# A change to a kernel

A Trainium2 kernel in raw Bass. Each change is traced through the code before it is run; then its result is given, and at the end why.

## The inputs

From the reference program:

~~~python
kernel_name = 'mk_gnn_preln_d1_gnn_r32_4f10e0'
_drawn_inputs = setup_inputs
def setup_inputs(seed: int=0):
    np.random.seed(seed)
    _w = jnp.asarray
    def _rec_inputs():
        import jax
        import jax.numpy as jnp
        _gk = jax.random.key(seed)
        x = -0.0003713 + 1 * jax.random.normal(jax.random.fold_in(_gk, 1), (50000, 256), jnp.float32)
        src = jax.random.randint(jax.random.fold_in(_gk, 2), (50000,), 0, 50000, jnp.int32)
        dst = jnp.minimum((50000 * jax.random.uniform(jax.random.fold_in(_gk, 3), (50000,)) ** 2.0).astype(jnp.int32), 49999)
        _o = jnp.argsort(dst, stable=True)
        src = src[_o]
        dst = dst[_o]
        edge_type_7 = jax.random.randint(jax.random.fold_in(_gk, 12), (50000,), 0, 7, jnp.int32)
        return (x, src, dst, edge_type_7)
    x, src, dst, edge_type_7 = _rec_inputs()
    def _L0_gnn_setup():
        import jax, jax.numpy as jnp
        import numpy as np
        N = 50000
        E = 350000
        IN_C = 256
        OUT_C = 256
        N_EDGE_TYPE = 7
        key = jax.random.key(seed)
        k1, k2, k3, k4 = jax.random.split(key, 4)
        x = jax.random.normal(k1, (N, IN_C), dtype=jnp.float32)
        edge_index = jax.random.randint(k2, (2, E), 0, N, dtype=jnp.int64)
        edge_type = jax.random.randint(k3, (E,), 0, N_EDGE_TYPE, dtype=jnp.int64)
        avg_degree = 7
        std = np.sqrt(2.0 / float(avg_degree * IN_C + avg_degree * OUT_C))
        a = np.sqrt(3.0) * std
        weights = jax.random.uniform(k4, (N_EDGE_TYPE * IN_C, OUT_C), dtype=jnp.float32, minval=-a, maxval=a)
        return {'x': x, 'edge_index': edge_index, 'edge_type': edge_type, 'weights': weights}
    _L0_gnn_all = _L0_gnn_setup()
    _L0_gnn_in = {k: v for k, v in _L0_gnn_all.items() if k in ('weights',)}
    del _L0_gnn_all
    return {'x': x, 'src': src, 'dst': dst, 'edge_type_7': edge_type_7, 'L0_gnn_weights': _L0_gnn_in['weights']}
def setup_inputs(seed=0):
    import zlib
    import numpy as np
    out = dict(_drawn_inputs(seed))
    spreads = {}
    factors = {}
    for name, (base, spread) in spreads.items():
        noise = np.random.default_rng([zlib.crc32(name.encode()), seed]).standard_normal(out[name].shape)
        drawn = base * np.exp(spread * noise) if base else spread * noise
        out[name] = jnp.asarray(drawn.astype(out[name].dtype))
    for name, factor in factors.items():
        out[name] = (out[name] * factor).astype(out[name].dtype)
    return out
~~~

## The kernel

This version passes the check below. Parts that the changes do not touch are left out, as marked.

~~~python
from contextlib import ExitStack
import concourse.bass as bass
from concourse import mybir
ALU = mybir.AluOpType
ACT = mybir.ActivationFunctionType
AX = mybir.AxisListType
F32 = mybir.dt.float32
F16 = mybir.dt.float16
I32 = mybir.dt.int32
P = 128
EPS = 1e-5
U = 4
R = 2 * U
AHEAD = 3
RS = 6
GROUPS = 4
WIN_P, WIN_R = 92, 2
WIN = WIN_P * WIN_R
ROW = 260
SENT = 65535
MASKED = 1024
def gnn_kernel(nc, x, src, dst, etype, weights, out):
    N, D = x.shape
    E = src.shape[0]
    T = weights.shape[0] // D
    KB = D // P
    EP = 125
    TILES = E // EP
    TG = TILES // GROUPS
    CH = (TG * EP + T * (P - 1)) // P
    NCH = GROUPS * CH
    SUP = 4 * P
    NS = -(-N // SUP)
    NB = 4 * NS
    LASTP = (N - (NS - 1) * SUP) // 4
    RB = TG // U
    CB = CH // U
    assert E == EP * TILES and TILES % (4 * U) == 0 and TG % U == 0 and CH % U == 0 and 2 * CH <= 512 and NB <= 512
    assert CB == RB + 1 and CH % R == 0 and (CB - AHEAD - 1) % 2 == 0 and NS % RS == 2 and E < SENT and N < SENT and T <= 8 and LASTP * 4 == N - (NS - 1) * SUP
    y_dram = nc.dram_tensor("y_by_position", (E + WIN, ROW), F32, kind="Internal").ap()
    with ExitStack() as ctx:
        def sb(name, shape, dt):
            return ctx.enter_context(nc.sbuf_tensor(name, shape, dt))
        def pb(name, shape, dt=F32):
            return ctx.enter_context(nc.psum_tensor(name, shape, dt))
        def sem(name):
            return ctx.enter_context(nc.semaphore(name))
        iota_b = sb("iota_b", [P, NB], F16)
        iota_f = sb("iota_f", [P, P], F32)
        rowidx = sb("rowidx", [P, WIN_R], F32)
        ones16 = sb("ones16", [P, P], F16)
        onesf = sb("onesf", [P, TILES], F32)
        zeros16 = sb("zeros16", [P, 512], F16)
# ... lines 54 to 59 left out
        W = sb("W", [P, KB, T, D], F32)
# ... lines 61 to 71 left out
        YW = RS * 4 * WIN_R * ROW
# ... lines 73 to 94 left out
        GW = 512
# ... lines 96 to 108 left out
        HT = 2 * U
# ... lines 110 to 120 left out
        XG, H, YB = R * D, 4 * D, R * ROW
        rows = sb("rows", [P, max(XG + 2 * H + YB, RS * 4 * D)], F32)
        xg = rows[:, 0:XG].rearrange("p (k c) -> p k c", k=R)
        h = rows[:, XG:XG + H].rearrange("p (k c) -> p k c", k=4)
        hT = rows[:, XG + H:XG + 2 * H].rearrange("p (k c) -> p k c", k=4)
        yb = rows[:, XG + 2 * H:XG + 2 * H + YB].rearrange("p (k c) -> p k c", k=R)
        xs = rows[:, 0:RS * 4 * D].rearrange("p (k c) -> p k c", k=RS)
        gidx = sb("gidx", [P, R], I32)
        sidx = sb("sidx", [P, R], I32)
        st = sb("st", [P, R, 6], F32)
        mv = sb("mv", [P, R, 2], F32)
        nm = sb("nm", [P, R], F32)
        sd = sb("sd", [P, R], F32)
        rstd = sb("rstd", [P, R], F32)
        ob = sb("ob", [P, 2, 4 * D], F32)
        ge = sb("ge", [P, 2, 4, WIN_R], F32)
        keym = sb("keym", [P, 2, 4, WIN_R], F16)
        key_i = sb("key_i", [P, 2, 2, 4, WIN_R], I32)
        local = sb("local", [P, 2, 4, WIN_R], F32)
        krow = sb("krow", [P, 2, 4 * WIN], F16)
        cnt = sb("cnt", [P, 2, 4 * WIN_R], F32)
        wgt = sb("wgt", [P, 2, 4 * WIN_R], F32)
        junkc = sb("junkc", [P, 8, WIN], F16)
        sel = sb("sel", [P, 2, 8, P], F32)
        pP = pb("pP", [P, 512])
        pM = pb("pM", [P, 512])
        pT = [pb(f"pT{n}", [P, 512]) for n in range(2)]
        pY = [pb(f"pY{n}", [P, 512]) for n in range(2)]
        pK = pb("pK", [P, 2, 512])
        pS = [*pY, *pT]
        s_load = sem("s_load")
        s_w = sem("s_w")
        s_const = sem("s_const")
        s_zrow = sem("s_zrow")
        s_zst = sem("s_zst")
        s_init = sem("s_init")
        s_hoh = sem("s_hoh")
        s_hmm = sem("s_hmm")
        s_set = sem("s_set")
        s_hrow = sem("s_hrow")
        s_rowcnt = sem("s_rowcnt")
# ... lines 162 to 180 left out
        s_st = sem("s_st")
        s_mv = sem("s_mv")
        s_nm = sem("s_nm")
        s_sd = sem("s_sd")
        s_rstd = sem("s_rstd")
        s_h = sem("s_h")
        s_tp = sem("s_tp")
        s_hT = sem("s_hT")
        s_y = sem("s_y")
        s_yb = sem("s_yb")
        s_win = [sem(f"s_win{n}") for n in range(RS)]
        s_key = sem("s_key")
        s_kbc = sem("s_kbc")
        s_krow = sem("s_krow")
        s_krowh = sem("s_krowh")
        s_cnt = sem("s_cnt")
        s_wgt = sem("s_wgt")
        s_inv = sem("s_inv")
        s_sel = sem("s_sel")
        s_sum = sem("s_sum")
        s_fin = sem("s_fin")
        s_finv = sem("s_finv")
        s_oin = sem("s_oin")
        s_ostep = sem("s_ostep")
        s_oout = sem("s_oout")
        s_out = [sem(f"s_out{n}") for n in range(2)]
        block = ctx.enter_context(nc.Block())
        CONSTS = 9
        INITS = 10
        ADDV = (3,)
        ADDP = [w for w in range(4) if w not in ADDV]
        NA = 4 - len(ADDV)
        KEYS = 4
        LOADS = 80
        TABS = 6
        FIRST, MIDDLE, LAST = 1, 2, 3
        def schedule(eng, turn):
            NONE = (0, False, None, None, None)
            LONE = (CB - AHEAD - 1) // 2
            def plain(m, perm=MIDDLE):
                return [(m, True, perm, None, None), (m + 1, True, MIDDLE, None, None)]
            def seam(g, more):
                q = g * CB + 2 * LONE
                m = g * RB + 2 * RB
                first = (m, False, LAST, g + 1, None)
                turn(q, [first, (m, True, None, None, g + 1) if more else NONE])
                turn(q + 2, plain(m + 1, FIRST) if more else [NONE, NONE], tabs=g + 1)
            turn(0, plain(RB + AHEAD), first=True)
            with eng.Fori(1, LONE) as i:
# ... lines 230 to 239 left out
        def _(sp):
            sp.dma_start(src_i[0:EP, :], src.rearrange("(p j) -> p j", j=TILES)).then_inc(s_load, 16)
            sp.dma_start(typ_i[0:EP, :], etype.rearrange("(p j) -> p j", j=TILES)).then_inc(s_load, 16)
            sp.dma_start(dst_i[0:EP, :], dst.rearrange("(p j) -> p j", j=TILES)).then_inc(s_load, 16)
            wv = weights.rearrange("(t b p) n -> b p t n", b=KB, p=P)
            for b in range(KB):
                sp.dma_start(W[:, b, :, :], wv[b]).then_inc(s_w, 16)
            sp.wait_ge(s_zrow, 1)
            sp.dma_start(y_dram[E:E + WIN, :].rearrange("(p r) c -> p (r c)", r=WIN_R),
                         zrow[0:WIN_P, :]).then_inc(s_zst, 16)
            sp.wait_ge(s_zst, 16)
            for k in range(R):
                sp.wait_ge(s_sc[k], 16 * NCH // R)
            def load(s, j, first, parts=P):
                _, starts = nc.values_load_multi_w_load_instructions(
                    bstart_i[0:1, bass.ds(s * 4, 4)], engines=[mybir.EngineType.SP], min_val=0, max_val=E)
                if not first:
                    sp.wait_ge(s_fin, (s - RS + 1) * NA)
                    sp.wait_ge(s_finv, (s - RS + 1) * len(ADDV))
                sp.dma_start(xs[0:parts, j, :],
                             x[bass.ds(s * SUP, 4 * parts), :].rearrange("(p w) c -> p (w c)", w=4)
                             ).then_inc(s_win[j], 16)
                for w in range(4):
                    sp.dma_start(yw[0:WIN_P, j, w, :],
                                 y_dram[bass.ds(starts[w], WIN), :].rearrange("(p r) c -> p (r c)", r=WIN_R)
                                 ).then_inc(s_win[j], 16)
            for j in range(RS):
                load(j, j, True)
            with sp.Fori(1, NS // RS) as t:
                for j in range(RS):
                    load(t * RS + j, j, False)
            load(NS - 2, 0, False)
            load(NS - 1, 1, False, LASTP)
        def add_edge(pool, bk, e):
            steps = [0]
            def step(ins):
                steps[0] += 1
                ins.then_inc(s_ostep, 1)
                pool.wait_ge(s_ostep, steps[0])
# ... lines 279 to 286 left out
            while n > 1:
                n //= 2
                step(pool.tensor_tensor(oeq[:, 0:n], oeq[:, 0:n], oeq[:, n:2 * n], ALU.add))
            step(pool.partition_all_reduce(ocnt[:, 0:1], oeq[:, 0:1], P, bass.bass_isa.ReduceOp.add))
            step(pool.tensor_tensor(ocnt[:, 1:2], ocnt[:, 0:1], minus1[:, :], ALU.pow))
            step(pool.tensor_scalar(orow[0:1, 0:D], orow[0:1, 0:D], ocnt[0:1, 1:2], None, ALU.mult))
            node = nc.s_assert_within((bk // 4) * SUP + bk % 4 + (key % P) * 4, 0, N - 1)
            pool.dma_start(out[bass.ds(node, 1), :], orow[0:1, 0:D], accum_op=ALU.add).then_inc(s_oout, 16)
            pool.wait_ge(s_oout, 16)
            for s in (s_oin, s_ostep, s_oout):
                pool.sem_clear(s)
            pool.dma_reset()
        @block.gpsimd
        def _(pool):
            small = dict(allow_small_or_imprecise_dtypes=True)
            pool.iota(iota_b[:, :], [[1, NB]], base=0, channel_multiplier=0, **small).then_inc(s_const, 1)
            pool.iota(iota_f[:, :], [[1, P]], base=0, channel_multiplier=0, **small).then_inc(s_const, 1)
            pool.iota(rowidx[:, :], [[1, WIN_R]], base=0, channel_multiplier=WIN_R, **small).then_inc(s_const, 1)
            pool.wait_ge(s_init, INITS)
            for t, ones, pattern, base, mult, op in (
                    (before16, ones16, [[1, P]], 0, -1, ALU.is_gt),
                    (notbefore16, ones16, [[-1, P]], 0, 1, ALU.is_ge),
                    (beforef, onesf, [[1, P]], 0, -1, ALU.is_gt),
                    (ident16, ones16, [[1, P]], 0, -1, ALU.is_equal),
                    (identf, onesf, [[1, P]], 0, -1, ALU.is_equal)):
                pool.affine_select(out=t[:, :], in_=ones[:, 0:P], pattern=pattern, compare_op=op, fill=0.0,
                                   base=base, channel_multiplier=mult).then_inc(s_const, 1)
            pool.memset(epsc[:, :], EPS).then_inc(s_const, 1)
            last_node = pool.to_reg(N - 1)
            last_edge = pool.to_reg(E - 1)
            done = pool.alloc_register("chunk_count")
            ahead = pool.alloc_register("gathered_count")
            pool.reg_mov(done, 0)
            pool.reg_mov(ahead, R)
            def gather(k, n, used=False):
                pool.wait_ge(s_start, 1)
                pool.wait_ge(s_gidx, n)
                if used:
                    pool.wait_ge(s_h, done)
                pool.indirect_dma_start(xg[:, k, :], None, x, bass.IndirectOffsetOnAxis(ap=gidx[:, k:k + 1], axis=0),
                                        bounds_check=last_node, oob_is_err=False).then_inc(s_gat[k], 16)
            def scatter(k):
                pool.wait_ge(s_start, 1)
                pool.wait_ge(s_sidx, done)
                pool.wait_ge(s_keys, done)
                pool.wait_ge(s_yb, done)
                pool.indirect_dma_start(y_dram[:, :], bass.IndirectOffsetOnAxis(ap=sidx[:, k:k + 1], axis=0),
                                        yb[:, k, :], None, bounds_check=last_edge, oob_is_err=False
                                        ).then_inc(s_sc[k], 16)
            for k in range(R):
# ... lines 337 to 346 left out
            for n in range(2):
                pool.wait_ge(s_out[n], 16 * NS // 2)
            for k in range(R):
                pool.wait_ge(s_sc[k], 16 * NCH // R)
            most = pool.value_load(big_i[0:1, 0:1], min_val=0, max_val=E)
            with pool.If(most > WIN):
                with pool.Fori(0, NB) as bk:
                    size = pool.value_load(bcnt_i[0:1, bass.ds(bk, 1)], min_val=0, max_val=E)
                    start = pool.value_load(bstart_i[0:1, bass.ds(bk, 1)], min_val=0, max_val=E)
                    end = pool.value_load(bend_i[0:1, bass.ds(bk, 1)], min_val=0, max_val=E)
                    with pool.If(size > WIN):
                        with pool.Fori(start, end) as e:
                            add_edge(pool, bk, e)
                        pool.nop()
                    pool.nop()
                pool.nop()
            pool.nop()
        @block.vector
        def _(v):
            for t, val in ((ones16, 1.0), (onesf, 1.0), (zeros16, 0.0), (xg, 0.0), (gidx, 0), (sidx, 0),
                           (yb, 0.0)):
                v.memset(t[:], val).then_inc(s_init, 1)
            v.memset(bucket_f[:, TILES:TILES + 1], 0.0).then_inc(s_init, 1)
            v.memset(zrow[:, :], 0.0).then_inc(s_zrow, 1)
            v.memset(gkey[:, :], -1.0).then_inc(s_init, 1)
            v.memset(minus1[:, :], -1.0).then_inc(s_init, 1)
            steps = [0]
            def link(ins):
                steps[0] += 1
                ins.then_inc(s_set, 1)
                v.wait_ge(s_set, steps[0])
            v.wait_ge(s_load, 48)
            S, Dn, Ty = src_i[0:EP, :], dst_i[0:EP, :], typ_i[0:EP, :]
            A, B, C, F = (t[0:EP, :] for t in t_i)
            link(v.tensor_scalar(A, S, 9, 2, ALU.arith_shift_right, ALU.logical_shift_left))
            link(v.tensor_scalar(B, S, 3, None, ALU.bitwise_and))
            link(v.tensor_tensor(C, A, B, ALU.bitwise_or))
            link(v.tensor_copy(bucket_f[0:EP, 0:TILES], C))
            link(v.tensor_copy(sub_f[0:EP, :], B))
# ... lines 386 to 388 left out
            link(v.tensor_tensor(is_sub[0:EP, :, :], sub_f[0:EP, :].unsqueeze(2).to_broadcast([EP, TILES, 4]),
                                 iota_f[0:EP, 0:4].unsqueeze(1).to_broadcast([EP, TILES, 4]), ALU.is_equal))
            def count(i, first=False):
                for n in range(2):
                    if not first:
                        v.wait_ge(s_hmm, i * 2 + n - 1)
                    v.tensor_tensor(ohs[0:EP, n, :, :], iota_b[0:EP, 0:NS].unsqueeze(1).to_broadcast([EP, HT, NS]),
                                    super_h[0:EP, bass.ds((i * 2 + n) * HT, HT)].unsqueeze(2)
                                    .to_broadcast([EP, HT, NS]), ALU.is_equal).then_inc(s_hoh, 1)
            count(0, True)
            with v.Fori(1, TILES // (2 * HT)) as i:
                count(i)
            v.wait_ge(s_hmm, TILES // HT)
            v.tensor_copy(hist[0:NS, :], pP[0:NS, 0:4]).then_inc(s_hrow, 1)
            link(v.tensor_scalar(A, S, 2, P - 1, ALU.arith_shift_right, ALU.bitwise_and))
            link(v.tensor_scalar(B, Ty, 7, None, ALU.logical_shift_left))
            link(v.tensor_tensor(C, A, B, ALU.bitwise_or))
            link(v.tensor_scalar(typ_f[0:EP, :], bucket_f[0:EP, 0:TILES], 1024.0, None, ALU.mult))
            v.wait_ge(s_init, INITS)
            link(v.tensor_tensor(gkey[0:EP, 0:TILES], typ_f[0:EP, :], C, ALU.add))
            link(v.tensor_scalar(bkey[:, :], iota_b[:, :], 1024.0, None, ALU.mult))
            link(v.tensor_scalar(A, Dn, SENT, 5, ALU.bitwise_xor, ALU.logical_shift_left))
            link(v.tensor_scalar(B, C, 31, None, ALU.bitwise_and))
# ... lines 412 to 419 left out
            for t in range(T):
                for g in range(GROUPS):
                    c = slice(g * TG, (g + 1) * TG)
                    v.tensor_tensor_scan(run_type[0:EP, t, c], onesf[0:EP, 0:TG], is_type[0:EP, t, c], 0.0,
                                         ALU.mult, ALU.add).then_inc(s_set, 1)
            steps[0] += T * GROUPS
            v.wait_ge(s_set, steps[0])
# ... lines 427 to 430 left out
            NTG = T * GROUPS
# ... lines 432 to 435 left out
            for g in range(GROUPS):
                link(v.tensor_tensor_scan(cend[:, g, :], onesf[:, 0:T], nch[:, g, :], 0.0, ALU.mult, ALU.add))
            link(v.tensor_tensor(nch[:, :, :], cend[:, :, :], nch[:, :, :], ALU.subtract))
            link(v.scalar_tensor_tensor(slotbase[0:EP, :, :], nch[0:EP, :, :].rearrange("p g t -> p t g"), float(P),
                                        tot[0:EP, 1, :].rearrange("p (t g) -> p t g", g=GROUPS), ALU.mult, ALU.add))
            for t in range(T):
                v.tensor_tensor(run_type[0:EP, t, :].rearrange("p (g j) -> p g j", g=GROUPS),
# ... lines 443 to 446 left out
            v.wait_ge(s_set, steps[0])
            link(v.tensor_tensor(run_type[0:EP, :, :], run_type[0:EP, :, :], is_type[0:EP, :, :], ALU.mult))
            link(v.tensor_reduce(typ_f[0:EP, :], run_type[0:EP, :, :].rearrange("p t j -> p j t"), AX.X, ALU.add))
            link(v.tensor_scalar(A, typ_f[0:EP, :], -1.0, None, ALU.add))
# ... lines 451 to 471 left out
            link(v.tensor_copy(big_i[:, :], big[:, :]))
            v.tensor_tensor(blen[:, :], bcnt[:, :], bfit[:, :], ALU.mult).then_inc(s_start, 1)
            v.wait_ge(s_start, 1)
            def rank_hot(n, k, first=False):
                if not first:
                    v.wait_ge(s_run, n - U + 1)
                v.tensor_scalar(oh[0:EP, k, :], iota_b[0:EP, :], bucket_f[0:EP, bass.ds(n, 1)], None,
                                ALU.is_equal).then_inc(s_oh, 1)
            def rank_read(n, k):
                v.wait_ge(s_pre, n + 1)
                v.tensor_tensor_reduce(junk[0:EP, :], oh[0:EP, k, :], pP[0:EP, 0:NB], 1.0, 0.0, ALU.mult, ALU.add,
                                       pos4[0:EP, k:k + 1]).then_inc(s_rank, 1)
            def rank_pieces(m):
                v.wait_ge(s_rank, m * U + U)
                c = bass.ds(m * U, U)
                v.scalar_tensor_tensor(pos_key[0:EP, c], pos4[0:EP, :], -32.0, pos_key[0:EP, c], ALU.mult, ALU.add
                                       ).then_inc(s_small, 1)
            def perm_hot(n, k, first):
                if not first:
                    v.wait_ge(s_perm, n - U + 1)
                v.tensor_scalar(ohhi[0:EP, k, :], iota_b[0:EP, 0:CH], slot_hi[0:EP, bass.ds(n, 1)], None,
                                ALU.is_equal).then_inc(s_hi, 1)
                v.tensor_scalar(ohlo[0:EP, k, :], iota_b[0:EP, 0:P], slot_lo[0:EP, bass.ds(n, 1)], None,
                                ALU.is_equal).then_inc(s_lo, 1)
# ... lines 496 to 512 left out
            def stats(q, k, b):
                j = b % 2 * U + k
                v.wait_ge(s_gat[j], q * (16 // 2) + (16 if b % 2 == 0 else 8))
                v.bn_stats(st[:, j, :], xg[:, j, :]).then_inc(s_st, 1)
            def means(q, b):
                v.reg_add(stats_end, stats_end, U)
                v.wait_ge(s_start, 1)
                v.wait_ge(s_st, stats_end)
                for k in range(U):
                    j = b % 2 * U + k
                    v.bn_aggr(mv[:, j, :], st[:, j, :]).then_inc(s_mv, 1)
                v.wait_ge(s_mv, q * U + U)
                j = b % 2 * U
                v.tensor_scalar(nm[:, j:j + U], mv[:, j:j + U, 0], -1.0, None, ALU.mult).then_inc(s_nm, 1)
            def inverse(q, b):
                v.wait_ge(s_sd, q + 1)
                j = b % 2 * U
                v.reciprocal(rstd[:, j:j + U], sd[:, j:j + U]).then_inc(s_rstd, 1)
            def batch(q, b, m, rank, perm, tab=None, first_rank=False, first_perm=False, last=False):
                if b is not None:
                    inverse(q, b)
                for k in range(U):
                    if b is not None and not (last and (b == 1 or k == U - 1)):
                        if k < U - 1:
                            stats(q + 1, k + 1, b + 1)
# ... lines 538 to 543 left out
                    if rank:
                        if k == 0 and not first_rank:
                            v.wait_ge(s_small, m)
                        rank_read(m * U + k, k)
                        rank_hot(m * U + k + 1, (k + 1) % U, first_rank and k + 1 < U)
                if rank:
                    rank_pieces(m)
                if tab is not None:
                    tables(tab)
            rank_hot(0, 0, True)
# ... lines 554 to 565 left out
            def turn(q, items, first=False, last=False, tabs=None):
                for b, (m, rank, perm, tab, _) in enumerate(items):
                    batch(q + b, b, m, rank, perm, tab, last=last)
            schedule(v, turn)
            def windows(s, j, waited, first=False):
                q, par = slice(0, WIN_P), j % 2
                v.wait_ge(s_win[j], waited)
                key = yw[q, j, :, :].rearrange("p w (r c) -> p w r c", r=WIN_R)[:, :, :, D]
                b4 = blen[q, bass.ds(s * 4, 4)].unsqueeze(2).to_broadcast([WIN_P, 4, WIN_R])
                r4 = rowidx[q, :].unsqueeze(1).to_broadcast([WIN_P, 4, WIN_R])
                v.tensor_tensor(ge[q, par, :, :], r4, b4, ALU.is_ge).then_inc(s_key, 1)
                v.tensor_copy(key_i[q, par, 0, :, :], key).then_inc(s_key, 1)
                v.wait_ge(s_key, s * KEYS + 2)
                v.scalar_tensor_tensor(keym[q, par, :, :], ge[q, par, :, :], float(MASKED), key, ALU.mult, ALU.max
                                       ).then_inc(s_key, 1)
                v.tensor_scalar(key_i[q, par, 1, :, :], key_i[q, par, 0, :, :], P - 1, None, ALU.bitwise_and
                                ).then_inc(s_key, 1)
                v.wait_ge(s_key, s * KEYS + 4)
                v.scalar_tensor_tensor(local[q, par, :, :], ge[q, par, :, :], float(P), key_i[q, par, 1, :, :],
                                       ALU.mult, ALU.add).then_inc(s_wgt, 1)
            def add_x(s, j, stores, parts=P):
                for w in ADDV:
                    v.wait_ge(s_sum, s * 4 + w + 1)
                    if w == ADDV[0] and stores is not None:
                        v.wait_ge(s_out[j % 2], stores)
                    v.tensor_tensor(ob[0:parts, j % 2, w * D:(w + 1) * D], pS[w][0:parts, 0:D],
                                    xs[0:parts, j, w * D:(w + 1) * D], ALU.add).then_inc(s_finv, 1)
            def selections(s, j, first=False, before=None):
                q, par = slice(0, WIN_P), j % 2
                v.wait_ge(s_krowh, s + 1)
                v.wait_ge(s_krow, s + 1)
                for w in range(4):
                    for r in range(WIN_R):
                        a = w * WIN_R + r
                        v.tensor_scalar(junkc[q, a, :], krow[q, par, w * WIN:(w + 1) * WIN],
                                        keym[q, par, w, r:r + 1], 0.0, ALU.is_equal, ALU.add,
                                        accum_out=cnt[q, par, a:a + 1]).then_inc(s_cnt, 1)
                v.wait_ge(s_cnt, s * 8 + 8)
                v.reciprocal(wgt[q, par, :], cnt[q, par, :]).then_inc(s_inv, 1)
                v.wait_ge(s_inv, s + 1)
                v.wait_ge(s_wgt, s + 1)
                if not first:
                    v.wait_ge(s_sum, s * 4 - 4)
                for w in range(4):
                    if w == 2 and before is not None:
                        before()
                    for r in range(WIN_R):
                        a = w * WIN_R + r
                        v.tensor_scalar(sel[q, par, a, :], iota_f[q, :], local[q, par, w, r:r + 1],
                                        wgt[q, par, a:a + 1], ALU.is_equal, ALU.mult).then_inc(s_sel, 1)
            windows(0, 0, LOADS)
            for j in range(RS):
                if j + 1 < RS:
                    windows(j + 1, j + 1, LOADS)
                else:
                    windows(RS, 0, 2 * LOADS)
                selections(j, j, j < 2, None if j < 1 else lambda: add_x(j - 1, j - 1, None if j < 3 else 16 * ((j - 1) // 2)))
            with v.Fori(1, NS // RS) as t:
                for j in range(RS):
                    if j + 1 < RS:
                        windows(t * RS + j + 1, j + 1, t * LOADS + LOADS)
                    else:
                        windows(t * RS + RS, 0, t * LOADS + 2 * LOADS)
                    i = (j - 1) % RS
                    selections(t * RS + j, j, False,
                               lambda: add_x(t * RS + j - 1, i, t * (RS * 8) + (j - 1) // 2 * 16))
            windows(NS - 1, 1, (NS // RS + 1) * LOADS)
            full = NS // RS * (RS * 8)
            selections(NS - 2, 0, False, lambda: add_x(NS - 3, RS - 1, full - 16))
            selections(NS - 1, 1, False, lambda: add_x(NS - 2, 0, full))
            add_x(NS - 1, 1, full, LASTP)
        @block.tensor
        def _(pe):
            def mm(o, a, b, **k):
                return pe.matmul(o, a, b, skip_group_check=True, **k)
            pe.wait_ge(s_const, CONSTS)
            pe.wait_ge(s_init, INITS)
            def count(i, first=False):
                for n in range(2):
                    pe.wait_ge(s_hoh, i * 2 + n + 1)
                    for k in range(HT):
                        t = mm(pP[0:NS, 0:4], ohs[0:EP, n, k, :],
                               is_sub[0:EP, bass.ds((i * 2 + n) * HT + k, 1), :].rearrange("p a b -> p (a b)"),
                               start=first and n == 0 and k == 0, stop=True)
                    t.then_inc(s_hmm, 1)
            count(0, True)
            with pe.Fori(1, TILES // (2 * HT)) as i:
                count(i)
            pe.wait_ge(s_hrow, 1)
            for w in range(4):
                t = mm(pP[:, w * NS:(w + 1) * NS], hist[0:NS, w:w + 1].to_broadcast([NS, P]), identf[0:NS, 0:NS],
                       start=True, stop=True)
            t.then_inc(s_hrow, 1)
            NTG = T * GROUPS
            pe.wait_ge(s_rowcnt, 1)
            mm(pM[:, 0:NTG], beforef[0:EP, :], tot[0:EP, 0, :], start=True, stop=True)
            mm(pM[:, NTG:2 * NTG], onesf[0:EP, 0:P], tot[0:EP, 0, :], start=True, stop=True).then_inc(s_base, 1)
            pe.wait_ge(s_start, 1)
            mm(pP[0:EP, 0:NB], onesf[0:1, 0:EP], bstart[0:1, :], start=True, stop=True)
            def rank_in_tile(n, k):
                pe.wait_ge(s_oh, n + 1)
                mm(pP[0:EP, 0:NB], before16[0:EP, 0:EP], oh[0:EP, k, :], start=False, stop=True).then_inc(s_pre, 1)
            def rank_rest(n, k):
                pe.wait_ge(s_rank, n + 1)
                mm(pP[0:EP, 0:NB], notbefore16[0:EP, 0:EP], oh[0:EP, k, :], start=False, stop=True
                   ).then_inc(s_run, 1)
            def permute(n, k):
                pe.wait_ge(s_lo, n + 1)
                pe.wait_ge(s_val, n * 2 + 2)
                mm(pM[:, 0:2 * CH], ohlo[0:EP, k, :], vals[0:EP, k, :, :].rearrange("p a c -> p (a c)"),
                   start=False, stop=True).then_inc(s_perm, 1)
            def clear_slots(g=None):
                if g is not None:
                    pe.wait_ge(s_tab, g * TABS + 1)
                mm(pM[:, 0:2 * CH], zeros16[0:EP, 0:P], zeros16[0:EP, 0:2 * CH], start=True, stop=True)
            def transposes(c, j):
                pe.wait_ge(s_h, c + 1)
                for b in range(KB):
                    t = pe.transpose(pT[j % 2][:, b * P:(b + 1) * P], h[:, j % 4, b * P:(b + 1) * P], identf[:, :])
                t.then_inc(s_tp, 1)
            def product(c, j, typ, first):
                pe.wait_ge(s_hT, c + 1)
                if not first:
                    pe.wait_ge(s_yb, c - 1)
                for b in range(KB):
                    t = mm(pY[j % 2][:, 0:D], hT[:, j % 4, b * P:(b + 1) * P],
                           W[:, b, bass.ds(typ, 1), :].rearrange("p a d -> p (a d)"), start=b == 0, stop=b == KB - 1)
                t.then_inc(s_y, 1)
            def prep_tile(m, k, rank, perm):
                if rank:
                    rank_rest(m * U + k, k)
                    rank_in_tile(m * U + k + 1, (k + 1) % U)
                if perm and (perm != FIRST or k > 0):
                    permute((m - 1) * U + k - 1, (k - 1) % U)
                if perm == LAST and k == U - 1:
                    permute((m - 1) * U + k, k)
            def prep(m, rank, perm):
                for k in range(U):
                    prep_tile(m, k, rank, perm)
# ... lines 705 to 707 left out
            prep(1, True, FIRST)
            with pe.Fori(2, RB) as m:
                prep(m, True, MIDDLE)
            prep(RB, False, LAST)
            prep(RB, True, None)
            clear_slots(0)
            prep(RB + 1, True, FIRST)
            with pe.Fori(2, AHEAD) as i:
                prep(i + RB, True, MIDDLE)
            pe.wait_ge(s_w, 16 * KB)
            transposes(0, 0)
            def turn(q, items, first=False, last=False, tabs=None):
                _, types = nc.values_load_multi_w_load_instructions(
                    ctyp_i[0:1, bass.ds(q * U, R)], engines=[mybir.EngineType.PE], min_val=0, max_val=T - 1)
                for b, (m, rank, perm, _, clear) in enumerate(items):
                    for k in range(U):
                        j = b * U + k
                        c = q * U + j
                        if not (last and j == R - 1):
                            transposes(c + 1, j + 1)
                        product(c, j, types[j], first and j < 2)
                        prep_tile(m, k, rank, perm)
                    if clear is not None:
                        clear_slots(clear)
            schedule(pe, turn)
            def key_rows(s, j, first=False):
                pe.wait_ge(s_key, s * KEYS + 3)
                if not first:
                    pe.wait_ge(s_krowh, s)
                    pe.wait_ge(s_krow, s)
                for w in range(4):
                    for r in range(WIN_R):
                        o = (w % 2) * WIN + r * WIN_P
                        t = mm(pK[:, w // 2, o:o + WIN_P],
                               keym[0:WIN_P, j % 2, w, r:r + 1].to_broadcast([WIN_P, P]),
                               ident16[0:WIN_P, 0:WIN_P], start=True, stop=True)
                t.then_inc(s_kbc, 1)
            def sums(s, j, first=False, parts=P):
                for w in range(4):
                    if first:
                        pe.wait_ge(s_win[j], LOADS)
                    elif w in ADDV:
                        pe.wait_ge(s_finv, (s - 1) * len(ADDV) + ADDV.index(w) + 1)
                    else:
                        pe.wait_ge(s_fin, (s - 1) * NA + ADDP.index(w) + 1)
                    if w not in ADDV:
                        mm(pS[w][0:parts, 0:D], identf[0:parts, 0:parts], xs[0:parts, j, w * D:(w + 1) * D],
                           start=True, stop=False)
                    pe.wait_ge(s_sel, s * 8 + w * 2 + 2)
                    for r in range(WIN_R):
                        a = w * WIN_R + r
                        t = mm(pS[w][0:parts, 0:D], sel[0:WIN_P, j % 2, a, 0:parts],
                               yw[0:WIN_P, j, w, r * ROW:r * ROW + D], start=w in ADDV and r == 0, stop=r == WIN_R - 1)
                    t.then_inc(s_sum, 1)
            key_rows(0, 0, True)
            for j in range(RS):
                key_rows(j + 1, (j + 1) % RS)
                sums(j, j, first=j < 1)
            with pe.Fori(1, NS // RS) as t:
                for j in range(RS):
                    key_rows(t * RS + j + 1, (j + 1) % RS)
                    sums(t * RS + j, j)
            key_rows(NS - 1, 1)
            sums(NS - 2, 0)
            sums(NS - 1, 1, parts=LASTP)
        @block.scalar
        def _(act):
            act.wait_ge(s_const, CONSTS)
            def values(n, k, m):
                if k == 0:
                    act.wait_ge(s_small, m)
                act.wait_ge(s_hi, n + 1)
                for a, t in ((0, dst_key), (1, pos_key)):
                    act.activation(vals[0:EP, k, a, :], ohhi[0:EP, k, :], ACT.Copy,
                                   scale=t[0:EP, bass.ds(n, 1)]).then_inc(s_val, 1)
            def gather_index(c, j):
                act.activation(gidx[:, j:j + 1], dst_t[:, bass.ds(c, 1)], ACT.Copy).then_inc(s_gidx, 1)
            def scatter_index(c, j):
                act.activation(sidx[:, j:j + 1], pos_t[:, bass.ds(c, 1)], ACT.Copy).then_inc(s_sidx, 1)
                act.activation(yb[:, j, D:D + 1], key_t[:, bass.ds(c, 1)], ACT.Copy).then_inc(s_keys, 1)
            def deviation(q, b):
                act.wait_ge(s_mv, q * U + U)
                j = b % 2 * U
                act.activation(sd[:, j:j + U], mv[:, j:j + U, 1], ACT.Sqrt, bias=epsc[:, :]).then_inc(s_sd, 1)
            def centre(c, j, q):
                act.wait_ge(s_nm, q + 1)
                j = j % R
                act.activation(h[:, j % 4, :], xg[:, j, :], ACT.Relu, bias=nm[:, j:j + 1]).then_inc(s_h, 1)
            def transposed(c, j):
                act.wait_ge(s_tp, c + 1)
                act.activation(hT[:, j % 4, :], pT[j % 2][:, 0:D], ACT.Copy).then_inc(s_hT, 1)
            def evacuate(c, j, q):
                act.wait_ge(s_y, c + 1)
                act.wait_ge(s_rstd, q + 1)
                act.activation(yb[:, j, 0:D], pY[j % 2][:, 0:D], ACT.Copy, scale=rstd[:, j:j + 1]).then_inc(s_yb, 1)
            def prep(m):
                for k in range(U):
                    values((m - 1) * U + k, k, m)
# ... lines 806 to 816 left out
            def turn(q, items, first=False, last=False, tabs=None):
                if tabs is not None:
                    act.wait_ge(s_tab, tabs * TABS + TABS)
                for b, (m, _, perm, _, _) in enumerate(items):
                    for k in range(U):
                        j = b * U + k
                        c = q * U + j
                        if not last:
                            act.wait_ge(s_gat[j], q * 8 + 16)
                            gather_index(c + R, j)
                        if not first:
                            act.wait_ge(s_sc[j], q * 8)
                        scatter_index(c, j)
                        if perm:
                            values((m - 1) * U + k, k, m)
                        if not (last and j + 2 >= R):
                            if (j + 2) % U == 0:
                                deviation(q + (j + 2) // U, (j + 2) // U)
                            centre(c + 2, j + 2, q + (j + 2) // U)
                        if not (last and j + 1 >= R):
                            transposed(c + 1, j + 1)
                        evacuate(c, j, q + b)
            schedule(act, turn)
            def key_row(s, j, first=False):
                act.wait_ge(s_kbc, s + 1)
                if not first:
                    act.wait_ge(s_cnt, s * 8 - 8)
                for a in range(2):
                    t = act.activation(krow[0:WIN_P, j % 2, a * 2 * WIN:(a + 1) * 2 * WIN],
                                       pK[0:WIN_P, a, 0:2 * WIN], ACT.Copy)
                    t.then_inc(s_krowh, 1) if a == 0 else t.then_inc(s_krow, 1)
            def finish(s, j, stores, parts=P):
                for w in ADDP:
                    act.wait_ge(s_sum, s * 4 + w + 1)
                    if w == ADDP[0] and stores is not None:
                        act.wait_ge(s_out[j % 2], stores)
                    act.activation(ob[0:parts, j % 2, w * D:(w + 1) * D], pS[w][0:parts, 0:D], ACT.Copy
                                   ).then_inc(s_fin, 1)
                act.wait_ge(s_fin, (s + 1) * NA)
                act.wait_ge(s_finv, (s + 1) * len(ADDV))
                act.dma_start(out[bass.ds(s * SUP, 4 * parts), :].rearrange("(p w) c -> p (w c)", w=4),
                              ob[0:parts, j % 2, :]).then_inc(s_out[j % 2], 16)
            key_row(0, 0, True)
            for j in range(RS):
                key_row(j + 1, (j + 1) % RS, first=j < 1)
                finish(j, j, None if j < 2 else 16 * (j // 2))
            with act.Fori(1, NS // RS) as t:
                for j in range(RS):
                    key_row(t * RS + j + 1, (j + 1) % RS)
                    finish(t * RS + j, j, t * (RS * 8) + j // 2 * 16)
            key_row(NS - 1, 1)
            finish(NS - 2, 0, NS // RS * (RS * 8))
            finish(NS - 1, 1, NS // RS * (RS * 8), LASTP)
            for n in range(2):
                act.wait_ge(s_out[n], 16 * NS // 2)
_INS = ["x", "src", "dst", "edge_type_7", "L0_gnn_weights"]
def kernel(**inputs):
    import numpy as _np
    import concourse.bacc as _bacc
    from concourse import mybir as _mybir
    from concourse.bass_utils import run_bass_kernel_spmd as _run
    nc = _bacc.Bacc("TRN2", target_bir_lowering=False, num_devices=1)
    arrays, args = {}, []
    for name in _INS:
        a = _np.ascontiguousarray(inputs[name])
        arrays[f"in_{name}_dram"] = a
        args.append(nc.dram_tensor(f"in_{name}_dram", a.shape, _mybir.dt.from_np(a.dtype), kind="ExternalInput").ap())
    shape = inputs["x"].shape
    args.append(nc.dram_tensor("out_0_dram", shape, _mybir.dt.float32, kind="ExternalOutput").ap())
    gnn_kernel(nc, *args)
    r = _run(nc, [arrays], core_ids=[0])
    return r.results[0]["out_0_dram"]
~~~

## The check

Each version is built for the chip and then run in the instruction-level simulator with its race detector on. The run must end, and the outputs must be finite and agree with the reference within bounds. A version can fail by a data race, a semaphore race, a deadlock, NaN or inf, wrong values, a read of memory that it has not written, or a refusal by the build. The simulator fills memory that was never written with NaN and refuses most reads of bytes that still belong to an earlier tile.

## Change 1, to the kernel above

~~~diff
--- before.py
+++ after.py
@@ -140,6 +140,8 @@
         krow = sb("krow", [P, 2, 4 * WIN], F16)
         cnt = sb("cnt", [P, 2, 4 * WIN_R], F32)
         wgt = sb("wgt", [P, 2, 4 * WIN_R], F32)
+        negwgt = sb("negwgt", [P, 2, WIN_R], F32)
+        dist = sb("dist", [P, 2, WIN_R, P], F32)
         junkc = sb("junkc", [P, 8, WIN], F16)
         sel = sb("sel", [P, 2, 8, P], F32)
         pP = pb("pP", [P, 512])
@@ -196,6 +198,9 @@
         s_cnt = sem("s_cnt")
         s_wgt = sem("s_wgt")
         s_inv = sem("s_inv")
+        s_neg = sem("s_neg")
+        s_dist = sem("s_dist")
+        s_sela = sem("s_sela")
         s_sel = sem("s_sel")
         s_sum = sem("s_sum")
         s_fin = sem("s_fin")
@@ -207,7 +212,7 @@
         block = ctx.enter_context(nc.Block())
         CONSTS = 9
         INITS = 10
-        ADDV = (3,)
+        ADDV = (1, 3)
         ADDP = [w for w in range(4) if w not in ADDV]
         NA = 4 - len(ADDV)
         KEYS = 4
@@ -302,6 +307,8 @@
             pool.iota(iota_b[:, :], [[1, NB]], base=0, channel_multiplier=0, **small).then_inc(s_const, 1)
             pool.iota(iota_f[:, :], [[1, P]], base=0, channel_multiplier=0, **small).then_inc(s_const, 1)
             pool.iota(rowidx[:, :], [[1, WIN_R]], base=0, channel_multiplier=WIN_R, **small).then_inc(s_const, 1)
+            for t, val in ((xg, 0.0), (gidx, 0), (sidx, 0), (yb, 0.0)):
+                pool.memset(t[:], val).then_inc(s_init, 1)
             pool.wait_ge(s_init, INITS)
             for t, ones, pattern, base, mult, op in (
                     (before16, ones16, [[1, P]], 0, -1, ALU.is_gt),
@@ -363,8 +370,7 @@
             pool.nop()
         @block.vector
         def _(v):
-            for t, val in ((ones16, 1.0), (onesf, 1.0), (zeros16, 0.0), (xg, 0.0), (gidx, 0), (sidx, 0),
-                           (yb, 0.0)):
+            for t, val in ((ones16, 1.0), (onesf, 1.0), (zeros16, 0.0)):
                 v.memset(t[:], val).then_inc(s_init, 1)
             v.memset(bucket_f[:, TILES:TILES + 1], 0.0).then_inc(s_init, 1)
             v.memset(zrow[:, :], 0.0).then_inc(s_zrow, 1)
@@ -581,6 +587,8 @@
                 v.tensor_scalar(key_i[q, par, 1, :, :], key_i[q, par, 0, :, :], P - 1, None, ALU.bitwise_and
                                 ).then_inc(s_key, 1)
                 v.wait_ge(s_key, s * KEYS + 4)
+                if not first:
+                    v.wait_ge(s_sela, s * 2 - 2)
                 v.scalar_tensor_tensor(local[q, par, :, :], ge[q, par, :, :], float(P), key_i[q, par, 1, :, :],
                                        ALU.mult, ALU.add).then_inc(s_wgt, 1)
             def add_x(s, j, stores, parts=P):
@@ -606,17 +614,18 @@
                 v.wait_ge(s_wgt, s + 1)
                 if not first:
                     v.wait_ge(s_sum, s * 4 - 4)
-                for w in range(4):
+                v.tensor_scalar(negwgt[q, par, :], wgt[q, par, 3 * WIN_R:], -1.0, None, ALU.mult).then_inc(s_neg, 1)
+                for w in range(3):
                     if w == 2 and before is not None:
                         before()
                     for r in range(WIN_R):
                         a = w * WIN_R + r
                         v.tensor_scalar(sel[q, par, a, :], iota_f[q, :], local[q, par, w, r:r + 1],
                                         wgt[q, par, a:a + 1], ALU.is_equal, ALU.mult).then_inc(s_sel, 1)
-            windows(0, 0, LOADS)
+            windows(0, 0, LOADS, True)
             for j in range(RS):
                 if j + 1 < RS:
-                    windows(j + 1, j + 1, LOADS)
+                    windows(j + 1, j + 1, LOADS, j < 1)
                 else:
                     windows(RS, 0, 2 * LOADS)
                 selections(j, j, j < 2, None if j < 1 else lambda: add_x(j - 1, j - 1, None if j < 3 else 16 * ((j - 1) // 2)))
@@ -753,7 +762,10 @@
                     if w not in ADDV:
                         mm(pS[w][0:parts, 0:D], identf[0:parts, 0:parts], xs[0:parts, j, w * D:(w + 1) * D],
                            start=True, stop=False)
-                    pe.wait_ge(s_sel, s * 8 + w * 2 + 2)
+                    if w < 3:
+                        pe.wait_ge(s_sel, s * 6 + w * 2 + 2)
+                    else:
+                        pe.wait_ge(s_sela, s * 2 + 2)
                     for r in range(WIN_R):
                         a = w * WIN_R + r
                         t = mm(pS[w][0:parts, 0:D], sel[0:WIN_P, j % 2, a, 0:parts],
@@ -845,6 +857,22 @@
                     t = act.activation(krow[0:WIN_P, j % 2, a * 2 * WIN:(a + 1) * 2 * WIN],
                                        pK[0:WIN_P, a, 0:2 * WIN], ACT.Copy)
                     t.then_inc(s_krowh, 1) if a == 0 else t.then_inc(s_krow, 1)
+            def selection(s, j, first=False):
+                q, par = slice(0, WIN_P), j % 2
+                act.wait_ge(s_wgt, s + 1)
+                if not first:
+                    act.wait_ge(s_sela, s * 2 - 2)
+                for r in range(WIN_R):
+                    act.activation(dist[q, par, r, :], iota_f[q, :], ACT.Abs, scale=-1.0,
+                                   bias=local[q, par, 3, r:r + 1]).then_inc(s_dist, 1)
+                act.wait_ge(s_dist, s * 2 + 2)
+                act.wait_ge(s_neg, s + 1)
+                if not first:
+                    act.wait_ge(s_sum, s * 4 - 4)
+                for r in range(WIN_R):
+                    a = 3 * WIN_R + r
+                    act.activation(sel[q, par, a, :], dist[q, par, r, :], ACT.Relu, scale=negwgt[q, par, r:r + 1],
+                                   bias=wgt[q, par, a:a + 1]).then_inc(s_sela, 1)
             def finish(s, j, stores, parts=P):
                 for w in ADDP:
                     act.wait_ge(s_sum, s * 4 + w + 1)
@@ -859,13 +887,17 @@
             key_row(0, 0, True)
             for j in range(RS):
                 key_row(j + 1, (j + 1) % RS, first=j < 1)
+                selection(j, j, first=j < 2)
                 finish(j, j, None if j < 2 else 16 * (j // 2))
             with act.Fori(1, NS // RS) as t:
                 for j in range(RS):
                     key_row(t * RS + j + 1, (j + 1) % RS)
+                    selection(t * RS + j, j)
                     finish(t * RS + j, j, t * (RS * 8) + j // 2 * 16)
             key_row(NS - 1, 1)
+            selection(NS - 2, 0)
             finish(NS - 2, 0, NS // RS * (RS * 8))
+            selection(NS - 1, 1)
             finish(NS - 1, 1, NS // RS * (RS * 8), LASTP)
             for n in range(2):
                 act.wait_ge(s_out[n], 16 * NS // 2)
~~~

### Trace

1. Hunks in order.
   - `negwgt` [P,2,2] and `dist` [P,2,2,P] F32 are added, 16 + 2048 bytes per partition.
   - `s_neg`, `s_dist` and `s_sela` are added.
   - `ADDV` becomes (1, 3), so `ADDP` = [0, 2] and `NA` = 2.
   - Memsets of `xg`, `gidx`, `sidx` and `yb` move from vector to gpsimd, still on `s_init`.
   - `windows` waits on `s_sela` before writing `local`.
   - `selections` writes `negwgt` and builds only windows 0 to 2. `windows(0)` and `windows(1)` are flagged first.
   - PE `sums` waits `s_sel` at 6 per step, or `s_sela` for window 3.
   - ACT gains `selection`, which writes `dist` and `sel` columns 6 and 7, and is called before each `finish`.

2. Sizes: N=50000 and SUP=512 give NS=98 and LASTP=84. The steady loop runs t=1..15, steps 6 to 95; the tail is 96 and 97. SBUF growth is about 2 KiB and the total cannot be formed, since many allocations are left out. PSUM is unchanged: pP, pM, two pT, two pY and two banks of pK.

3. Does `s_init` still reach 10? Vector gives 3 (ones16, onesf, zeros16), then bucket_f, gkey and minus1, so 6. Gpsimd gives 4. The total equals INITS, and each printed wait asks for all 10, so no subset of increments can meet it. Gpsimd issues its memsets ahead of its own `pool.wait_ge(s_init, INITS)`, so nothing is circular.

4. Can anyone touch the moved buffers before the gpsimd memsets finish? ACT writes `gidx`, `sidx` and `yb` only after `act.wait_ge(s_const, CONSTS)`. The ninth `s_const` increment is issued behind gpsimd's wait for 10, which covers completion of the memsets. Gathers into `xg` wait `s_start`, which vector raises after its own `v.wait_ge(s_init, INITS)`. The targets are SBUF, which gpsimd may write. Parts of `batch` and `schedule` are left out, but the visible waits bracket these accesses.

5. ADDV counts. In step s, `add_x` gives 2 `s_finv` and `finish` gives 2 `s_fin`. PE at window 1 waits `s_finv` at (s-1)*2+1, at window 3 (s-1)*2+2; window 2 waits `s_fin` (s-1)*2+2. `load` waits (s-5)*2 on both, which is steps 0..s-6 complete, the former owner of slot j. All are derived from `len(ADDV)` or `NA`.
   For window 1, `start=w in ADDV and r == 0` opens the bank by the selection product and the identity matmul is skipped, so `xs` is added once, by vector. `xs` was waited for in `windows(s)`. Bank pY[1] is now read by vector, after `s_sum` 4s+2. PE does not rewrite it before the matching `s_finv`, and ACT's `finish` reads only pY[0] and pT[0]. No bank is shared at one time.

6. `ob`: vector writes quarters 1 and 3, ACT quarters 0 and 2. `add_x` waits `s_out` at `w == ADDV[0]`, now 1, which precedes both vector writes. ACT waits both `s_fin` and `s_finv` at (s+1)*2 before its DMA.

7. The new selection value. `dist` = |local - iota|, both integers in fp32. `sel` = Relu(wgt - wgt*dist): distance 0 gives wgt, distance 1 gives exactly 0, larger gives a negative number clipped to 0. Masked rows have local = 128 + key, so the distance from 0..127 is at least 1. Is `wgt` finite? Each key counts at least itself in `krow`, so cnt >= 1. The result matches is_equal times wgt. The ScalarE page of the Trainium skill gives `out = func(scale * in + bias)` with [128,1] pointer operands, and lists relu and abs among the filler functions of every set. The bias and scale are [92,1] F32 at the same partitions as the input.

8. Producers for ACT `selection(s)`. `local` comes by `s_wgt` s+1. `negwgt` and `wgt` come by `s_neg` s+1; vector waited `s_inv` before writing `negwgt`, so `wgt` has landed. `dist` is read after `s_dist` 2s+2, two increments per step. `iota_f` is covered by `s_const`. PE reads columns 6 and 7 after `s_sela` 2s+2 and the rest after `s_sel`: for s=1, w=2 that is 6+4+2=12, exactly two steps of six.

9. Overwrites of the two-slot buffers.
   - `sel` 6 and 7: ACT waits `s_sum` 4s-4, so sums 0..s-2 are complete.
   - `dist`: ACT waits `s_sela` 2s-2, which covers step s-2. Steps 0 and 1 have no predecessor.
   - `local`: `windows(s)` waits `s_sela` 2s-2, steps 0..s-2. The ACT reads of `local` precede that, since the Relu pair waits on `s_dist`.
   - `wgt`: does `reciprocal` in `selections(s)` overwrite bytes ACT still reads for s-2? It runs ahead of the `s_sum` wait, so that wait does not help. However, `windows(s+1)` is issued before `selections(s)` and waits `s_sela` 2s, covering steps 0..s-1. At s=1, `windows(2)` waits 2. At s=2, `windows(3)` waits 4. At s=96, `windows(97)` waits 192, covering through 95. For s=97 there is no later windows call, but that same 192 covers step 95, the previous user of parity 1.
   - `negwgt`: the same wait covers it.

10. Can the new waits form a cycle? ACT's order is key_row(s), selection(s-1), finish(s-1), key_row(s+1). Vector's order is windows(s+1), selections(s), with `add_x(s-1)` between windows 1 and 2.
   `windows(s+1)` needs ACT selection(s-1), which needs `s_neg` s from selections(s-1), already issued on vector, and `s_sum` 4(s-2), sums through s-3. ACT's preceding finish(s-2) needs `s_finv` from `add_x(s-2)`, inside selections(s-1), also earlier. key_row(s) needs key_rows(s) on PE, whose `s_key` 4s+3 comes from windows(s).
   Then finish(s-1) needs `add_x(s-1)`, which waits `s_sum` 4s; PE sums(s-1) window 3 needs `s_sela` 2s, produced before finish(s-1) on ACT. PE sums(s) window 1 needs `add_x(s-1)`, which depends on sums(s-1). Each arrow points backward.

11. First trips: selection(0) needs `s_neg` 1 from selections(0), which needs key_row(0) and windows(1), the latter free of the `s_sela` wait. Middle, s=6: windows(6) waits 10, five selections, 0..4; ACT selection(4) needs selections(4), done. Tail: finish(96) waits `s_finv` 194, from `add_x(96)` inside selections(97). That needs sums(96), fed by selection(96) ahead of finish(96). selection(97) then needs `s_neg` 98, raised early in selections(97). The final `add_x(97)` waits `s_sum` 392, fed by selection(97).

12. The counts, orderings and arithmetic hold throughout. The riskiest new access is ACT's read of `wgt` as bias against vector's next `reciprocal`; it is closed by `v.wait_ge(s_sela, s * 2 - 2)` in the `windows` call issued one step ahead. Remaining doubt lies in the unformed SBUF total and left-out lines. The forecast is a pass.

Verdict before the run: it passes the check (chance of passing: 88 in 100).

### Result

The version passed the check.

## Why change 1 passed

A near version failed with a data race:

~~~text
RaceCondition: Single-core race (core 0)
WRITE(local) without proper synchronization with prior op READ(local) which is Activation instruction #3405, but this WRITE is only synchronized with Activation instructions through #3402.
Prior Instruction I-9547 : ACT Activation wait:S[s_wgt]>=1 out=[dt.float32@dist_set:[[512, 92], [1, 128]]] in=[dt.float32@iota_f_set:[[128, 92], [1, 128]], dt.float32@local_set+6:[[16, 92], [1, 1]], -1, 0] func=ActivationFunctionType.Abs  update:S[s_dist]++1
[cut]
~~~

From that version to this one:

~~~diff
--- before.py
+++ after.py
@@ -588,4 +588,6 @@
                                 ).then_inc(s_key, 1)
                 v.wait_ge(s_key, s * KEYS + 4)
+                if not first:
+                    v.wait_ge(s_sela, s * 2 - 2)
                 v.scalar_tensor_tensor(local[q, par, :, :], ge[q, par, :, :], float(P), key_i[q, par, 1, :, :],
                                        ALU.mult, ALU.add).then_inc(s_wgt, 1)
@@ -621,8 +623,8 @@
                         v.tensor_scalar(sel[q, par, a, :], iota_f[q, :], local[q, par, w, r:r + 1],
                                         wgt[q, par, a:a + 1], ALU.is_equal, ALU.mult).then_inc(s_sel, 1)
-            windows(0, 0, LOADS)
+            windows(0, 0, LOADS, True)
             for j in range(RS):
                 if j + 1 < RS:
-                    windows(j + 1, j + 1, LOADS)
+                    windows(j + 1, j + 1, LOADS, j < 1)
                 else:
                     windows(RS, 0, 2 * LOADS)
~~~

The change gives `local` a reader on another engine. ACT's `selection` uses `bias=local[q, par, 3, r:r + 1]`. `local` has two parity slots, so `windows(s)` rewrites what ACT reads for step s-2. In the passing kernel before the change, the only printed reads of `local` are vector's own, in `selections`, and vector also writes it.

The guard is `v.wait_ge(s_sela, s * 2 - 2)` before that write. ACT raises `s_sela` twice per step, so the count covers steps 0 to s-2. Each such Relu pair follows `act.wait_ge(s_dist, s * 2 + 2)`, so both Abs reads of `local` are complete. For steps 0 and 1, which have no earlier user of their slot, the flags `True` and `j < 1` skip the wait.

The near version lacks these lines. Its message names the Abs with `local_set+6`, waiting `s_wgt` at 1: step 0, window 3, row 0. The write is likely that of `windows(2)`, which is issued before `selections(1)`. By then vector's latest wait on ACT's work is `v.wait_ge(s_krow, s + 1)` at s=0. That is likely what "only synchronized with Activation instructions through #3402" reports, short of #3405.

The deciding rule comes from the message and the code: a cross-engine overwrite needs a wait that covers the read. The same wait also covers `wgt` and `negwgt`, but vector's waits on `s_sum` cover those already: `add_x(s-2)`, inside `selections(s-1)`, waits for all of `sums(s-2)`, whose window 3 waited for `s_sela` of step s-2. Only `local`, written one step ahead in `windows`, needed the new wait.

On a chip. No chip run of this version is shown, and a pass in the simulator leaves that open.

The trace in hindsight. The forecast was right. Step 9 decided it: it named the `local` overwrite, counted `s_sela` 2s-2 as steps 0..s-2, and noted that the Relu pair waits on `s_dist`. The near version's message confirms that this was the place to look. Step 12 took ACT's read of `wgt` for the riskiest access, while the one that raced in the near version was `local`; `wgt` is covered by `s_sum` through `add_x` as well. The recount agrees: `s_init` 6 + 4 = 10, `s_sel` 12 at s=1 and w=2, `s_finv` 194, `s_sum` 392, and `s_sela` 192 for `windows(97)`. Step 2 could not form the SBUF total, and step 4 partly rested on left-out lines of `batch` and `schedule`; the pass settles both for this build and simulator run.

To carry over. When work on a double-buffered tile moves to a second engine, check every buffer that engine now reads, and find before the owner's next write to the slot a wait that counts those reads as complete.
